# A change to a kernel

A Trainium2 kernel in raw Bass. Each change is traced through the code before it is run; then its result is given, and at the end why.

## The inputs

The reference program's inputs, by name, type and shape:

~~~text
x: float32 [4, 512, 256]
ctx_1024: float32 [4, 512, 256]
itok_BxS2_4_31999: int32 [4, 512]
ctxb_2048x64: float32 [4, 512, 64]
mask_1xS2_bf0: bool [1, 512]
L0_xattn_m_norm_w: float32 [256]
L0_xattn_in_proj_w: float32 [256, 1288]
L0_xattn_conv_w: float32 [768, 4]
L0_xattn_conv_b: float32 [768]
L0_xattn_dt_bias: float32 [8]
L0_xattn_A_log: float32 [8]
L0_xattn_D_skip: float32 [8]
L0_xattn_gnorm_w: float32 [512]
L0_xattn_out_proj_w: float32 [512, 256]
L0_xattn_ca_ln_w: float32 [256]
L0_xattn_ca_ln_b: float32 [256]
L0_xattn_Wq: float32 [256, 256]
L0_xattn_Wk: float32 [256, 256]
L0_xattn_Wv: float32 [256, 256]
L0_xattn_Wo: float32 [256, 256]
L1_xattn_W_q: float32 [256, 128]
L1_xattn_W_k: float32 [256, 128]
L1_xattn_W_v: float32 [256, 128]
L1_xattn_W_o: float32 [128, 256]
L1_xattn_w1: float32 [256, 256]
L1_xattn_b1: float32 [256]
L1_xattn_w2: float32 [256, 256]
L1_xattn_b2: float32 [256]
L2_xattn_q_norm_g: float32 [256]
L2_xattn_q_norm_b: float32 [256]
L2_xattn_kv_norm_g: float32 [256]
L2_xattn_kv_norm_b: float32 [256]
L2_xattn_Wq: float32 [256, 256]
L2_xattn_Wk: float32 [256, 256]
L2_xattn_Wv: float32 [256, 256]
L2_xattn_Wo: float32 [256, 256]
L2_xattn_bo: float32 [256]
L3_xattn_A: float32 [64, 64]
L3_xattn_Bmat: float32 [256, 64]
L3_xattn_Cmat: float32 [64, 256]
L3_xattn_W_in: float32 [256, 256]
L3_xattn_b_in: float32 [256]
L3_xattn_W_qkv: float32 [768, 256]
L3_xattn_b_qkv: float32 [768]
L3_xattn_W_o: float32 [256, 256]
L3_xattn_b_o: float32 [256]
L3_xattn_W_prog: float32 [256, 64]
L3_xattn_b_prog: float32 [256]
L3_xattn_g1: float32 [256]
L3_xattn_beta1: float32 [256]
L3_xattn_g2: float32 [256]
L3_xattn_beta2: float32 [256]
~~~

## The kernel

This version passes the check below. Parts that the changes do not touch are left out, as marked.

~~~python
from contextlib import ExitStack
import numpy as np
import concourse.bass as bass
from concourse import mybir
F32 = mybir.dt.float32
BF16 = mybir.dt.bfloat16
I32 = mybir.dt.int32
ALU = mybir.AluOpType
ACT = mybir.ActivationFunctionType
AX = mybir.AxisListType.X
P = 128
NB = 4
T = 512
D = 256
KD = D // P
NCH = T // P
NT = NB * NCH
# ... lines 18 to 24 left out
HM = 8
HP = DI // HM
XBC = DI + 2 * NST
XG = XBC // P
# ... lines 29 to 54 left out
FIRST_QUAD = [min(i for i, (g, _) in enumerate(QUADS) if g == G) for G in range(NS)]
OCTETS = [(G, w) for G, (c, li, b) in enumerate(STAGES) for w in range(LAYERS[li].quads // 2)]
OCTET_AT = {gw: o for o, gw in enumerate(OCTETS)}
# ... lines 58 to 68 left out
def pack_plan():
    sizes = [
        ("ident", P), ("neghalf", 1), ("inv512", 1),
        ("kvg2", KD), ("kvb2", KD), ("g31", KD), ("b31", KD), ("bk3", KD),
        ("mnorm", KD), ("gnorm", 4), ("convw", XG * CONV), ("convb", XG), ("dtb", HM), ("alog", HM), ("dskip", HM),
# ... lines 74 to 80 stand in the diff
        ("wq3", KD * 256), ("wo3", KD * 256), ("bq3", KD), ("bo3", 256),
        ("win3", KD * 256), ("bin3", KD), ("bmat3", KD * S3), ("g32", KD), ("b32", KD),
        ("at3", S3), ("cmat3", 256),
# ... lines 84 to 91 left out
CUTS = [0] + [PLAN[name][0] for name in ("wk0", "wv0", "inw", "wq0")] + [NPACK]
def after_steps(li):
    step = dict(rd=0, rdT=1, on=2, wo=2, add=3)
# ... lines 95 to 116 left out
def build(nc, x, ctx_in, probs, maskf, pack, kd, vd, out):
    with ExitStack() as stack:
        def sb(name, shape, dt=F32):
            return stack.enter_context(nc.sbuf_tensor(name, shape, dt))
        sems = {}
        def sem(name):
            if name not in sems:
                sems[name] = stack.enter_context(nc.semaphore(name))
            return sems[name]
        W = sb("W", [P, NPACK])
        def w(name, parts=None):
            a, n = PLAN[name]
            v = W[:, a:a + n]
            return v if parts is None else v.rearrange("p (k n) -> p k n", k=parts)
# ... lines 131 to 133 left out
        def wide(ap, n):
            return ap.unsqueeze(2).to_broadcast([P, ap.shape[1], n])
        RES = sb("RES", [P, NT, D])
        res_by_b = RES[:, :, :].rearrange("p (c b) d -> p c b d", b=NB)
        CX = sb("CX", [P, NT, D])
        UTraw = sb("UT", [P, (T + 1) * NB])
# ... lines 140 to 142 left out
        UT = UTraw[0:S3, :].rearrange("p (t b) -> p t b", b=NB)
# ... lines 144 to 149 left out
        negA = sb("negA", [P, HM])
# ... lines 151 to 184 left out
        XT = [(arena[:, 17920:18944] if b == 0 else CX[:, (b - 1) * NCH:b * NCH, :].rearrange("p a d -> p (a d)")
               ).rearrange("p (k t) -> p k t", k=KD) for b in range(NB)]
        dts = UTraw[:, 0:12 * NT * HM].rearrange("p (i a h) -> p i a h", i=12, a=NT)
        Hst = SSraw[:, :].rearrange("p (b n) -> p b n", b=NB)
        a2 = Carve(arena[:, rest:17920])
        class Room:
            def __init__(self, at, seg, i):
                self.y, self.y2, self.xdt, self.zt, self.xr, self.xw, uT = (at.take(DI) for _ in range(7))
                self.uT = uT.rearrange("p (k n) -> p k n", k=4)
                self.seg = seg.rearrange("p (h n) -> p h n", h=HM)
                self.BG = sb(f"BG{i}", [P, 2, P])
                self.st = sb(f"stm{i}", [P, 4])
# ... lines 197 to 203 stand in the diff
        Ks = [kroom.take(KD * T).rearrange("p (g t) -> p g t", g=KD) for _ in range(4)]
        Vs = [a3.take(NCH * D).rearrange("p (k n) -> p k n", k=NCH) for _ in range(4)]
# ... lines 206 to 218 left out
        ps = stack.enter_context(nc.psum_tensor("ps", [P, 8, 512], F32))
        bank = [[ps[:, 4 * s + i, :] for i in range(4)] for s in range(2)]
        psT = ps[:, 4, :]
# ... lines 222 to 227 stand in the diff
            b, at = divmod(k, NCH)
            return None if at == 0 else (b, 2 * (at - 1) + j)
        def number(bg):
            return bg[0] * XG + bg[1]
        def early_out(i):
            at = (ps[:, i // 2, :] if i < 8 else psT if i < 10 else psX[0])
            return at[:, i % 2 * D:i % 2 * D + D]
        warm = sb("warm", [P, 1])
# ... lines 236 to 250 left out
        def _(sp):
# ... lines 252 to 270 left out
            for k in range(NT):
                b, kt = divmod(k, NCH)
                sp.wait_ge(sem("c_dve"), k + 1)
# ... lines 274 to 301 left out
        def _(pool):
# ... lines 303 to 306 left out
            pool.memset(ones_b[:, :], 1.0).then_inc(sem("zeroed"), 1)
            for i in range(NF):
                ins = pool.memset(xpad[i][:, 0:CONV - 1], 0.0)
            ins.then_inc(sem("zeroed"), 1)
# ... lines 311 to 318 left out
            def sum_probs():
                pool.wait_ge(sem("pb_in"), 16)
                nc.gpsimd.tensor_tensor(pbs, pb[:, :, 0, :], pb[:, :, 1, :], ALU.add).then_inc(sem("mod_pb"), 1)
                for i in range(2, NCH):
                    pool.wait_ge(sem("mod_pb"), i - 1)
                    nc.gpsimd.tensor_tensor(pbs, pbs, pb[:, :, i, :], ALU.add).then_inc(sem("mod_pb"), 1)
            def gate_root(k):
# ... lines 326 to 329 left out
                nc.gpsimd.tensor_scalar(t[:, 1:2], t[:, 0:1], 1.0 / DI, 4.0 * EPS, ALU.mult, ALU.add).then_inc(sem("m2_ve"), 1)
# ... lines 331 to 338 left out
            for k in range(NT):
                if k + 2 < NT:
                    c_root(k + 2)
                if k % NCH == NCH - 1 and k + 1 < NT:
# ... lines 343 to 358 stand in the diff
                    norm("pre", 3, 0)
                    norm("pre", 4, 1)
# ... lines 361 to 365 left out
            pool.memset(UT[:, 0, :], 0.0).then_inc(sem("zeroed"), 1)
# ... lines 367 to 382 left out
        def _(act):
            act.wait_ge(sem("par_c"), 16)
            nc.scalar.activation(warm[:, :], col("bk3", 0), ACT.Identity)
            def ctx_ev(k):
                X, s = side[k % 2], k % 2
                act.wait_ge(sem("c_tpn"), k + 1)
# ... lines 389 to 405 left out
            def ctx_values(k):
                act.wait_ge(sem("c_proj"), 4 * k + 3)
                nc.scalar.copy(VS[k % 2][:, 0:384], side[k % 2][0][:, 0:384]).then_inc(sem("c_act"), 1)
            def keep_xT(b):
                act.wait_ge(sem("xt_tp"), 2 * b + 1)
                if b == 0:
                    act.wait_ge(sem("zeroed"), 2)
                nc.scalar.activation(XT[b][:, 0, :], item[0], ACT.Identity, scale=col("mnorm", 0)).then_inc(sem("xt_act"), 1)
            def keep_item(k, j):
# ... lines 415 to 420 left out
                g = f % XG
                nc.scalar.copy(xpad[f % NF][:, CONV - 1:], item[j])
                nc.scalar.activation(acc[f % NF], item[j], ACT.Identity, bias=col("convb", g),
                                     scale=col("convw", g * CONV + CONV - 1)).then_inc(sem("m_fa"), 1)
            def silu(k, j):
# ... lines 426 to 428 left out
                b, g = divmod(f, XG)
                act.wait_ge(sem("m_fc"), (f + 1) * (CONV - 1))
                if f == (NB - 1) * XG:
# ... lines 432 to 434 left out
            for k in range(NT):
# ... lines 436 to 438 left out
                    ctx_ev(k + 1)
                if k == 3:
# ... lines 441 to 449 stand in the diff
                    keep_item(k, 0)
                    keep_item(k, 1)
# ... lines 452 to 454 left out
                if k < NT - 1:
                    keep_item(k, 0)
# ... lines 457 to 464 stand in the diff
                    ins = nc.scalar.activation(first_xT_of[b][:, kk, :], first_bank(b)[:, kk * P:(kk + 1) * P], ACT.Identity,
                                               bias=col("lnb0", kk), scale=col("lng0", kk))
                ins.then_inc(sem("L0_xT"), 1)
            def first_qT(b):
                act.wait_ge(sem("L0_q"), b + 1)
# ... lines 470 to 476 stand in the diff
                r, X = rooms[k % 2], bank[k % 2]
                def intra_weights():
# ... lines 479 to 481 left out
                    for i in range(2):
                        ins = nc.scalar.activation(r.seg[:, 4 * i:4 * i + 4, :].rearrange("p g n -> p (g n)"), X[1 + i], ACT.Exp)
                    ins.then_inc(sem("m_E"), 1)
                if k < NT:
# ... lines 486 to 492 left out
                    nc.scalar.copy(r.BG[:, 0, :], X[0][:, 0:NST])
                    nc.scalar.copy(r.xr, X[3]).then_inc(sem("m_xr"), 1)
                    if k == 0:
                        intra_weights()
                        decays()
                if k:
# ... lines 499 to 501 left out
                    nc.scalar.copy(rooms[(k - 1) % 2].uT.rearrange("p k n -> p (k n)"), bank[(k - 1) % 2][1]).then_inc(sem("m_uT"), 1)
# ... lines 503 to 531 left out
            def keep_last_uT():
                act.wait_ge(sem("m_utp"), NT)
                act.wait_ge(sem("m_out"), NT - 2)
                nc.scalar.copy(rooms[(NT - 1) % 2].uT.rearrange("p k n -> p (k n)"), bank[(NT - 1) % 2][1]).then_inc(sem("m_uT"), 1)
# ... lines 536 to 542 left out
            def evac_xT(name, n, i, g=None, bias=None):
                act.wait_ge(sem(f"{name}_xtp"), n)
                src = psX[i]
                if g is None:
                    nc.scalar.copy(xT[i].rearrange("p k n -> p (k n)"), src[:, 0:D]).then_inc(sem(f"{name}_xT"), 1)
# ... lines 548 to 572 left out
            def chain_of(o, b):
# ... lines 574 to 606 left out
                nc.scalar.copy(UT[:, c * P + 1:(c + 1) * P + 1, b], psX[i][0:S3, 0:P]).then_inc(sem("u_out"), 1)
# ... lines 608 to 629 left out
            def keep_values(Q):
# ... lines 631 to 641 left out
                else:
                    nc.scalar.copy(ov[o % 2][:, q % 2 * P:(q % 2 + 1) * P], psT[:, 0:P]).then_inc(sem("u_cv"), 1)
# ... lines 644 to 678 left out
        def _(dve):
            def mask_parts():
                nc.vector.tensor_scalar(m_tmp[:, 0, :], m_row[:, :].bitcast(I32), -1e9, None, ALU.mult).then_inc(sem("mod_dve"), 1)
# ... lines 682 to 684 left out
                nc.vector.tensor_tensor(m_tmp[:, 1, :], m_tmp[:, 0, :], m_part[:, 0, :], ALU.subtract).then_inc(sem("mod_dve"), 1)
# ... lines 686 to 688 left out
                nc.vector.tensor_tensor(m_tmp[:, 2, :], m_tmp[:, 1, :], m_part[:, 1, :], ALU.subtract).then_inc(sem("mod_dve"), 1)
                dve.wait_ge(sem("mod_dve"), 5)
                nc.vector.tensor_copy(m_part[:, 2, :], m_tmp[:, 2, :]).then_inc(sem("mod_dve"), 1)
            def mod_rows():
                dve.wait_ge(sem("mod_mm"), 2)
                nc.vector.tensor_tensor(cm[S3:, :], item[0][S3:S3 + NB, 0:D], w("bprog3")[S3:S3 + NB, :],
                                        ALU.add).then_inc(sem("mod_dve"), 1)
            own = dict(stats=0, sums=0)
            def norm_stats(kind, n, i, src):
# ... lines 698 to 702 left out
                nc.vector.tensor_scalar(st[i][:, 8:9], st[i][:, 7:8], EPS, None, ALU.add).then_inc(sem(f"{kind}_ve"), 1)
            def norm_rows(kind, n, i, src, dst):
                dve.wait_ge(sem(f"{kind}_rs"), n)
                nc.vector.tensor_scalar(dst, src, st[i][:, 6:7], st[i][:, 9:10], ALU.subtract,
                                        ALU.mult).then_inc(sem(f"{kind}_nrm"), 1)
            def ctx_norm(k):
# ... lines 709 to 711 left out
                if k >= 2:
                    dve.wait_ge(sem("c_tpn"), k - 1)
# ... lines 714 to 722 left out
            def ctx_values(k):
# ... lines 724 to 726 left out
                dve.wait_ge(sem("c_act"), k + 1)
                if k == 0:
                    dve.wait_ge(sem("par_v"), 16)
                nc.vector.tensor_tensor(VS[s][:, 640:896], X[1][:, 256:512], w("bv3"), ALU.add).then_inc(sem("c_dve"), 1)
            def x_square(k):
# ... lines 732 to 739 left out
                if c == NCH - 1:
                    dve.wait_ge(sem("x_ss"), k + 1)
                    nc.vector.tensor_scalar(stx[:, 1, b, :], stx[:, 0, b, :], 1.0 / D, EPS, ALU.mult,
                                            ALU.add).then_inc(sem("x_ve"), 1)
# ... lines 744 to 748 left out
            def keep_xT(b):
                dve.wait_ge(sem("xt_tp"), 2 * b + 2)
                nc.vector.tensor_scalar(XT[b][:, 1, :], item[1], col("mnorm", 1), None, ALU.mult).then_inc(sem("xt_dve"), 1)
            def conv(k, j):
# ... lines 753 to 756 left out
                dve.wait_ge(sem("m_fa"), f + 1)
                for i in range(CONV - 1):
                    if i:
                        dve.wait_ge(sem("m_fc"), f * (CONV - 1) + i)
                    nc.vector.scalar_tensor_tensor(acc[f % NF], xpad[f % NF][:, i:i + T], col("convw", g * CONV + i),
                                                   acc[f % NF], ALU.mult, ALU.add).then_inc(sem("m_fc"), 1)
            def out_weights():
                dve.wait_ge(sem("par1"), 16)
                for k in range(4):
                    ins = nc.vector.tensor_scalar(w("outw", 4)[:, k, :], w("outw", 4)[:, k, :], col("gnorm", k), None, ALU.mult)
                ins.then_inc(sem("weights"), 1)
            def late_weights():
                dve.wait_ge(sem("par_late"), 16)
                nc.vector.tensor_scalar(at2[0:S3, 0:S3], W[0:S3, PLAN["at3"][0]:PLAN["at3"][0] + S3], 0.5, None, ALU.mult)
                nc.vector.tensor_scalar(bq3[:, :], w("bq3"), L3.scale, None, ALU.mult)
                nc.vector.tensor_scalar(half16q[:, :], w("half16"), L1.scale, None, ALU.mult)
                nc.vector.tensor_copy(cm[0:S3, :], W[0:S3, PLAN["cmat3"][0]:PLAN["cmat3"][0] + D]).then_inc(sem("weights"), 1)
            d = lambda k: dts[:, k, :, :]
            def time_steps(b):
                dve.wait_ge(sem("m_dt0"), b + 1)
                ins = nc.vector.tensor_tensor(dts[:, 0, b::NB, :], item[0][:, 0:NCH * HM].rearrange("p (c h) -> p c h", c=NCH),
                                              w("dtb").unsqueeze(1).to_broadcast([P, NCH, HM]), ALU.add)
# ... lines 779 to 815 stand in the diff
            ctx_norm(1)
            dve.wait_ge(sem("early_in"), 32)
            nc.vector.tensor_scalar(keep, keep.bitcast(I32), -1.0, 1.0, ALU.mult, ALU.add)
# ... lines 819 to 821 left out
            dve.wait_ge(sem("zeroed"), 2)
            for k in range(NT):
# ... lines 824 to 840 left out
                if k == NT - 2:
                    softplus_series()
# ... lines 843 to 848 stand in the diff
                if at == NCH - 1 and b + 1 < NB:
                    x_square(NCH * (b + 1) + at)
# ... lines 851 to 857 left out
                    out_weights()
            def first_stats(b):
# ... lines 860 to 865 stand in the diff
                if k == 1:
                    dve.wait_ge(sem("m_silu"), NB * XG)
                if k == NT // 2:
                    late_weights()
                if k == NT - 1:
                    first_rows(0)
                    first_rows(1)
                if k < NT:
                    dve.wait_ge(sem("m_xr"), k + 1)
                    nc.vector.tensor_tensor(r.BG[:, 1, :], X[0][:, P:2 * P], w("tri_le"), ALU.mult).then_inc(sem("m_M"), 1)
# ... lines 876 to 883 stand in the diff
                        dve.wait_ge(sem("m_intra"), k - 1)
                    nc.vector.tensor_tensor(hv(r.xdt), hv(r.xr), wide(dts[:, 10, k, :], HP), ALU.mult).then_inc(sem("m_xdt"), 1)
                    if k >= 2:
                        dve.wait_ge(sem("m_utp"), k - 1)
                    if c:
# ... lines 889 to 891 left out
                        nc.vector.tensor_tensor(hv(r.y), hv(X[1]), wide(dec[:, 0, k, :], HP), ALU.mult).then_inc(sem("m_y"), 1)
                    dve.wait_ge(sem("m_zt"), k + 1)
                    nc.vector.scalar_tensor_tensor(r.zt, r.zt, 1.0, X[3], ALU.add, ALU.mult).then_inc(sem("m_zs"), 1)
                    dve.wait_ge(sem("m_xD"), k + 1)
                    if c:
                        dve.wait_ge(sem("m_y"), Y_AT[k] + 1)
                        nc.vector.tensor_tensor(r.y, r.y, r.y2, ALU.add).then_inc(sem("m_y"), 1)
                if k:
                    dve.wait_ge(sem("m2_rs"), k)
                    dve.wait_ge(sem("m_out"), k)
                    nc.vector.scalar_tensor_tensor(RES[:, k - 1, :], bank[(k - 1) % 2][0][:, 0:D],
                                                   rooms[(k - 1) % 2].st[:, 2:3], RES[:, k - 1, :],
                                                   ALU.mult, ALU.add).then_inc(sem("m_x1"), 1)
# ... lines 905 to 909 left out
                if k < NT:
# ... lines 911 to 913 left out
                    nc.vector.tensor_tensor(r.y, r.y if c else r.y2, X[2], ALU.add).then_inc(sem("m_y"), 1)
                    dve.wait_ge(sem("m_y"), Y_AT[k + 1] - 1)
                    dve.wait_ge(sem("m_zs"), k + 1)
                    nc.vector.tensor_tensor(r.y, r.y, r.zt, ALU.mult).then_inc(sem("m_y"), 1)
                    if 0 < c < NCH - 1:
                        dve.wait_ge(sem("m_xw"), k + 1)
                        nc.vector.tensor_tensor(hv(r.xdt), hv(Hst[:, b, :]), wide(dec[:, 2, k, :], HP), ALU.mult).then_inc(sem("m_Hd"), 1)
# ... lines 921 to 927 left out
                    elif k < FT:
                        dve.wait_ge(sem("m_Hd"), k - NB + 1)
                        dve.wait_ge(sem("m_state"), k + 1)
                        nc.vector.tensor_tensor(Hst[:, b, :], r.xdt, X[3], ALU.add).then_inc(sem("m_H"), 1)
            q, X = rooms[(NT - 1) % 2], bank[(NT - 1) % 2]
            def last_sum():
                dve.wait_ge(sem("m2_rs"), NT)
                dve.wait_ge(sem("m_out"), NT)
                nc.vector.scalar_tensor_tensor(RES[:, NT - 1, :], X[0][:, 0:D], q.st[:, 2:3], RES[:, NT - 1, :],
                                               ALU.mult, ALU.add).then_inc(sem("m_x1"), 1)
# ... lines 938 to 945 left out
            def add(dst, src, other, name, n):
                nc.vector.tensor_tensor(dst, src, other, ALU.add).then_inc(sem(name), 1)
# ... lines 948 to 951 left out
            def chain_of(o, b):
# ... lines 953 to 959 left out
                nc.vector.reciprocal(rden[:, :], den[:, u0 % 32:u0 % 32 + 8]).then_inc(sem("rd"), 1)
# ... lines 961 to 967 left out
                else:
                    nc.vector.tensor_copy(rdw.rearrange("p (h n) -> p h n", h=8), wide(rden[:, :], 32)).then_inc(sem("rdw"), 1)
# ... lines 970 to 972 left out
                if l.dh == 16:
                    nc.vector.tensor_tensor(oT[i][:, wq, :], ov[o % 2][:, 0:P], X[:, D:D + P], ALU.mult).then_inc(sem("on"), 1)
                else:
                    nc.vector.tensor_tensor(oT[i][:, 0:2, :].rearrange("p a n -> p (a n)"), ov[o % 2], X[:, D:],
                                            ALU.mult).then_inc(sem("on"), 1)
# ... lines 978 to 994 left out
                if li == 2:
                    nc.vector.tensor_tensor(orows[i], X[:, D:2 * D], w("bo2"), ALU.add).then_inc(sem("L2_pre"), 1)
# ... lines 997 to 1005 left out
            def silu_step(c, j):
                n = c * P + j
                dve.wait_ge(sem("r_th"), n + 1)
                nc.vector.scalar_tensor_tensor(R2[0:S3, j + 1, :], th3[:, :], 1.0, psR[0:S3, NB * j:NB * (j + 1)],
                                               ALU.add, ALU.mult).then_inc(sem("r_r"), 1)
# ... lines 1011 to 1029 left out
            def keep_odd_values(Q):
# ... lines 1031 to 1036 left out
                nc.vector.scalar_tensor_tensor(ov[o % 2][:, 0:P], psT[:, 0:P], col("half16", 1), ov[o % 2][:, 0:P], ALU.mult,
                                               ALU.add).then_inc(sem("u_cv"), 1)
            def keep_turned(Q, a):
# ... lines 1040 to 1042 left out
                nc.vector.tensor_copy(PT[:, (4 * Q + a) % 8, :, :].rearrange("p k n -> p (k n)"),
                                      ps[:, a, :]).then_inc(sem("u_ev_dve"), 1)
# ... lines 1045 to 1071 left out
            nc.vector.tensor_scalar(R2[0:S3, 0, :], R2[0:S3, 0, :], 0.5, None, ALU.mult).then_inc(sem("e_half"), 1)
            for i in range((NCH - 1) * NB):
                dve.wait_ge(sem("o_mm"), (i | 1) + 1)
                nc.vector.tensor_tensor(RES[:, i, :], RES[:, i, :], early_out(i), ALU.add).then_inc(sem("o_row"), 1)
            dve.wait_ge(sem("e_r"), P)
            nc.vector.tensor_tensor(SS[0:S3, T - P:, :], R2[0:S3, 1:, :], UT[:, T - P + 1:, :], ALU.add).then_inc(sem("e_half"), 1)
            for b in range(NB):
                dve.wait_ge(sem("o_mm"), (NCH - 1) * NB + b + 1)
                row = RES[:, (NCH - 1) * NB + b, :]
                nc.vector.tensor_tensor(row, row, ps[:, b, 0:D], ALU.add).then_inc(sem("o_row"), 1)
        @block.tensor
        def _(pe):
            mm = nc.tensor.matmul
# ... lines 1085 to 1099 left out
            inw = w("inw", KD)
            def ctx_turn(k):
                X = side[k % 2]
                if k >= 2:
                    pe.wait_ge(sem("c_act"), k - 1)
# ... lines 1105 to 1108 left out
                turn(X[0][:, D:2 * D], cn[k % 2], KD).then_inc(sem("c_tpn"), 1)
            def ctx_keys(k):
                X, s = side[k % 2], k % 2
                pe.wait_ge(sem("c_ev"), k + 1)
                if k >= 2:
                    pe.wait_ge(sem("c_dve"), k - 1)
# ... lines 1115 to 1129 left out
            def items(k, j):
                b, at = divmod(k, NCH)
                if at == 0:
                    if k:
                        pe.wait_ge(sem("m_fa"), b * XG + j - 1)
# ... lines 1135 to 1147 left out
                else:
                    pe.wait_ge(sem("m_fa"), f - 1)
# ... lines 1150 to 1153 left out
                g = f % XG
                for kk in range(KD):
                    ins = mm(item[j], inw[:, kk, DI + g * P:DI + (g + 1) * P], XT[b][:, kk, :], start=kk == 0, stop=kk == KD - 1)
                ins.then_inc(sem("m_in"), 1)
            def time_steps(b):
                pe.wait_ge(sem("m_fa"), b * XG + 1)
                for c in range(NCH):
                    for kk in range(KD):
# ... lines 1162 to 1167 stand in the diff
                    ctx_turn(k + 1)
                if k == NT - 1:
# ... lines 1170 to 1175 stand in the diff
                if k < NT - 1:
                    items(k, 1)
                if k % NCH == 1:
                    time_steps(k // NCH)
                if k == 2:
                    pe.wait_ge(sem("m_fa"), 3)
                    pe.wait_ge(sem("mod_pb"), NCH - 1)
                    for b in range(NB):
                        ins = mm(item[0][0:S3, b:b + 1], pbs[:, b, :], w("inv512"), start=True, stop=True)
                    ins.then_inc(sem("mod_mm"), 1)
                if k == 3:
# ... lines 1187 to 1201 stand in the diff
            def first_q(b):
                pe.wait_ge(sem("L0_xT"), b + 1)
                proj_T(first_bank(b)[:, D:], "wq0", first_xT_of[b], L0.groups).then_inc(sem("L0_q"), 1)
            for k in range(NT):
                r, X = rooms[k % 2], bank[k % 2]
                if k == 1:
                    pe.wait_ge(sem("m_dec"), 1)
                    pe.wait_ge(sem("c_dve"), NT)
                    pe.wait_ge(sem("m_fa"), NB * XG)
                c, b = divmod(min(k, NT - 1), NB)
# ... lines 1212 to 1224 stand in the diff
                        pe.wait_ge(sem("m_silu"), XG * (k + 1))
                    for g in range(4):
                        nc.tensor.transpose(X[3][:, g * P:(g + 1) * P], xs[:, g, part], ident)
                    nc.tensor.transpose(X[0][:, 0:P], xs[:, 4, part], ident)
                    mm(X[0][:, P:2 * P], xs[:, 4, part], xs[:, 5, part], start=True, stop=True).then_inc(sem("m_rows"), 1)
# ... lines 1230 to 1234 left out
                if k < NT:
                    pe.wait_ge(sem("m_E"), k + 1)
                    if c:
                        pe.wait_ge(sem("m_H"), k - NB + 1)
                        mm(X[1], xs[:, 5, part], Hst[:, b, :], start=True, stop=True).then_inc(sem("m_z"), 1)
                if k > FT:
                    turn_last_rows()
                if k < NT:
                    pe.wait_ge(sem("m_xr"), k + 1)
                    for kk in range(KD):
                        ins = mm(X[3], XT[b][:, kk, part], inw[:, kk, 0:DI], start=kk == 0, stop=kk == KD - 1)
                    ins.then_inc(sem("m_z"), 1)
                if k:
                    pe.wait_ge(sem("m_uT"), k)
                    proj(bank[(k - 1) % 2][0][:, 0:D], "outw", rooms[(k - 1) % 2].uT, D, 4).then_inc(sem("m_out"), 1)
                if k == NT - 1:
# ... lines 1251 to 1253 left out
                        first_turn(b)
                    for b in FIRST_AT[NT - 2]:
                        first_q(b)
                    pe.wait_ge(sem("m_zs"), NT - 1)
                if k < NT:
                    pe.wait_ge(sem("m_M"), 2 * k + 2)
                    pe.wait_ge(sem("m_xdt"), k + 1)
                    for h in range(HM):
                        ins = mm(X[2][:, h * HP:(h + 1) * HP], r.seg[:, h, :], r.xdt[:, h * HP:(h + 1) * HP], start=True,
                                 stop=True)
                    ins.then_inc(sem("m_intra"), 1)
                    if k < FT:
                        pe.wait_ge(sem("m_xw"), k + 1)
                        pe.wait_ge(sem("m_zs"), k + 1)
                        mm(X[3], r.BG[:, 0, :], r.xw, start=True, stop=True).then_inc(sem("m_state"), 1)
# ... lines 1269 to 1277 left out
            def last_out():
                pe.wait_ge(sem("m_uT"), NT)
                proj(bank[(NT - 1) % 2][0][:, 0:D], "outw", rooms[(NT - 1) % 2].uT, D, 4).then_inc(sem("m_out"), 1)
# ... lines 1281 to 1294 left out
            def chain_of(o, b):
# ... lines 1296 to 1340 left out
                for kk in range(KD):
                    ins = mm(X[0:S3, 0:P], w("bmat3", KD)[:, kk, :], hT[i][:, kk, :], start=kk == 0, stop=kk == KD - 1)
                ins.then_inc(sem("u_u"), 1)
                if c + 1 < NCH:
# ... lines 1345 to 1351 stand in the diff
            def last_preload(part):
                a3 = PLAN["at3"][0]
                weight = W[0:S3, a3:a3 + S3]
                at = (NCH - 1) * P
                if part == 0:
                    pe.wait_ge(sem("r_last"), NCH - 1)
                    pe.wait_ge(sem("u_out"), NB * NCH - 1)
                    mm(psR[0:S3, :], weight, UT[:, at:at + P, :].rearrange("p t b -> p (t b)"),
                       start=True, stop=True, skip_group_check=True).then_inc(sem("e_pre"), 1)
                else:
                    pe.wait_ge(sem("u_out"), NB * NCH)
                    mm(psR[0:S3, NB:].rearrange("p (t b) -> p t b", b=NB)[:, :, NB - 1], weight, UT[:, at + 1:at + P, NB - 1],
                       start=False, stop=True, skip_group_check=True)
            def early_outs(h):
                for i in EARLY_OUT.get(h, ()):
# ... lines 1367 to 1372 left out
                    mm(early_out(i), SS[:, c * P:(c + 1) * P, b], cm[:, :], start=True, stop=True).then_inc(sem("o_mm"), 1)
# ... lines 1374 to 1389 left out
            def scores(Q):
# ... lines 1391 to 1401 left out
                for g in range(4):
                    rows = slice(32 * g, 32 * g + 32)
                    ins = mm(ps[:, g, :], qT[b][rows, q, :], Ks[G % 4][rows, l.key_group(q), :], start=True, stop=l is not L0)
                if l is L0:
                    for g in range(4):
                        rows = slice(32 * g, 32 * g + 3)
                        ins = mm(ps[:, g, :], ones_b[rows, :], m_rows[rows, :], start=False, stop=True)
                ins.then_inc(sem("u_s"), 1)
            def turn_weights(Q, a):
# ... lines 1411 to 1418 left out
                turn((ps[:, 0, :], ps[:, 1, :], psT, psT)[a], Pr[:, a, :], NCH).then_inc(sem("u_tp"), 1)
# ... lines 1420 to 1476 left out
            for b in range(NB):
                mm(ps[:, b, 0:D], SS[:, T - P:, b], cm[:, :], start=True, stop=True).then_inc(sem("o_mm"), 1)
def kernel(**inputs):
# ... lines 1480 to 1488 left out
    def rows(v):
# ... lines 1490 to 1496 left out
    vals = {
# ... lines 1498 to 1504 left out
        "bk3": chan(bqkv[D:2 * D]), "bv3": rows(bqkv[2 * D:]),
        "tri_le": (i[:, None] <= i[None, :]).astype(np.float32),
        "tri_gt": (i[:, None] > i[None, :]).astype(np.float32),
        "ones": np.ones((P, P), np.float32),
        "inw": parts(a("L0_xattn_in_proj_w")), "mnorm": chan(a("L0_xattn_m_norm_w")),
        "gnorm": chan(a("L0_xattn_gnorm_w")),
        "convw": parts(a("L0_xattn_conv_w")), "convb": chan(a("L0_xattn_conv_b")),
        "dtb": rows(a("L0_xattn_dt_bias")), "alog": rows(a("L0_xattn_A_log")), "dskip": rows(a("L0_xattn_D_skip")),
        "outw": parts(a("L0_xattn_out_proj_w")),
# ... lines 1514 to 1517 left out
        "b1": chan(a("L1_xattn_b1")), "b2": rows(a("L1_xattn_b2")),
        "wq2": parts(a("L2_xattn_Wq")), "wo2": parts(a("L2_xattn_Wo")),
        "qg2": chan(a("L2_xattn_q_norm_g")), "qb2": chan(a("L2_xattn_q_norm_b")), "bo2": rows(a("L2_xattn_bo")),
        "wq3": parts(wqkv[:D].T), "wo3": parts(a("L3_xattn_W_o").T), "bq3": chan(bqkv[:D]),
        "bo3": rows(a("L3_xattn_b_o")),
        "win3": parts(a("L3_xattn_W_in").T), "bin3": chan(a("L3_xattn_b_in")), "bmat3": parts(a("L3_xattn_Bmat")),
        "g32": chan(a("L3_xattn_g2")), "b32": chan(a("L3_xattn_beta2")),
# ... lines 1525 to 1530 stand in the diff
    }
    pack = np.zeros((P, NPACK), np.float32)
    for name, (first, n) in PLAN.items():
        pack[:, first:first + n] = vals[name]
    mask = np.zeros((T, 4), np.uint8)
    mask[:, 0] = a("mask_1xS2_bf0").reshape(-1).view(np.uint8)
    nc = bacc.Bacc("TRN2", target_bir_lowering=False, num_devices=1)
    arrays, aps = {}, []
    for name, arr in (("x", a("x")), ("ctx", a("ctx_1024")), ("probs", a("ctxb_2048x64")),
                      ("mask", mask.view(np.int32).reshape(-1)), ("pack", pack)):
        arr = np.ascontiguousarray(arr)
# ... lines 1542 to 1549 left out
~~~

## The check

Each version is built for the chip and then run in the instruction-level simulator with its race detector on. The run must end, and the outputs must be finite and agree with the reference within bounds. A version can fail by a data race, a semaphore race, a deadlock, NaN or inf, wrong values, a read of memory that it has not written, or a refusal by the build. The simulator fills memory that was never written with NaN and refuses most reads of bytes that still belong to an earlier tile.

## Change 1, to the kernel above

~~~diff
--- before.py
+++ after.py
@@ -74,7 +74,7 @@
         ("wk0", KD * 256), ("wk1", KD * 128), ("wk2", KD * 256), ("wk3", KD * 256),
         ("wv0", KD * 256), ("wv1", KD * 128), ("wv2", KD * 256), ("wv3", KD * 256),
         ("wprog3", 256), ("bprog3", 256), ("bv3", 256),
-        ("inw", KD * 1288), ("tri_le", P), ("tri_gt", P), ("ones", P), ("outw", 4 * 256),
+        ("inw", KD * 1288), ("tri_le", P), ("tri_gt", P), ("ones", P), ("head8", HM), ("outw", 4 * 256),
         ("wq0", KD * 256), ("wo0", KD * 256), ("lng0", KD), ("lnb0", KD),
         ("wq1", KD * 128), ("wo1", 256), ("w1", KD * 256), ("w2", KD * 256), ("b1", KD), ("b2", 256),
         ("wq2", KD * 256), ("wo2", 2 * 256), ("qg2", KD), ("qb2", KD), ("bo2", 256),
@@ -197,7 +197,11 @@
         seg0 = a2.take(HM * P)
         seg1 = a2.take(HM * P)
         rooms = [Room(Carve(W[:, PLAN["wk0"][0]:PLAN["wprog3"][0]]), seg0, 0), Room(a2, seg1, 1)]
-        dAm = sb("dAm", [P, HM, P])
+        dAm = sb("dAm", [P, 2, HM, P], BF16)
+        cs_parts = CX[:, 3 * NCH:, :].rearrange("p a d -> p (a d)").bitcast(BF16).rearrange("p (v k n) -> p v k n", v=2, k=NT)
+        ident_b = UTraw[:, 0:P].bitcast(BF16)[:, 0:P]
+        cs_i = UTraw[:, P:5 * P].bitcast(BF16).rearrange("p (m n) -> p m n", m=NT // 2)
+        cs_j = UTraw[:, 5 * P:9 * P].bitcast(BF16).rearrange("p (m n) -> p m n", m=NT // 2)
         dec = sb("dec", [P, 3, NT, HM])
         a3 = Carve(arena[:, :])
         kroom = Carve(W[:, PLAN["wk0"][0]:PLAN["bv3"][0]])
@@ -222,6 +226,7 @@
         psX = [ps[:, 5, :], ps[:, 6, :]]
         psR = ps[:, 7, :]
         ident = w("ident")
+        cs_T = [ps[:, n, :].bitcast(BF16).rearrange("p (m n) -> p m n", m=NT // 2) for n in (0, 7, 1)]
         side = [[ps[:, 3 * s + i, :] for i in range(3)] for s in range(2)]
         item = [ps[:, 6, :], ps[:, 7, :]]
         def item_of(k, j):
@@ -343,16 +348,24 @@
                     x_root(k // NCH + 1)
                 if k == 0:
                     sum_probs()
-            def masked_dA(k):
-                nc.gpsimd.tensor_tensor(dAm[:, :, :], w("tri_le").unsqueeze(1).to_broadcast([P, HM, P]),
-                                        wide(dts[:, 11, k, :], P), ALU.mult).then_inc(sem("m_dAm"), 1)
-            pool.wait_ge(sem("m_soft"), 19)
+                if k == NT - 3:
+                    pool.wait_ge(sem("c_tpn"), NT)
+                    pool.memset(cs_parts[:, :, :, :], 0.0).then_inc(sem("zeroed"), 1)
+                    pool.wait_ge(sem("zeroed"), 3)
+                    pool.memset(cs_parts[:, 0, :, 32:56], -1.0)
+                    pool.memset(cs_parts[:, 1, :, 0:24], 1.0).then_inc(sem("zeroed"), 1)
+            def head_rows(m):
+                nc.gpsimd.tensor_tensor(dAm[:, m % 2, :, :], cs_j[:, m, :].unsqueeze(1).to_broadcast([P, HM, P]),
+                                        wide(w("head8"), P), ALU.mult).then_inc(sem("m_dAm"), 1)
             pool.wait_ge(sem("par1"), 16)
-            masked_dA(0)
+            pool.wait_ge(sem("m_steps"), 24)
+            head_rows(0)
+            pool.wait_ge(sem("m_steps"), 25)
+            head_rows(1)
             for k in range(NT):
-                if k + 1 < NT:
+                if k % 2 and k + 3 < NT:
                     pool.wait_ge(sem("m_rows"), 2 * k + 1)
-                    masked_dA(k + 1)
+                    head_rows((k + 3) // 2)
                 if k == NT - 2:
                     norm("pre", 1, 0)
                 if k == NT - 1:
@@ -441,9 +454,9 @@
                     act.wait_ge(sem("mod_mm"), 1)
                     nc.scalar.copy(pmT[:, :], item[0][0:S3, 0:NB]).then_inc(sem("mod_pmT"), 1)
                 if k == NT - 2:
-                    act.wait_ge(sem("m_soft"), 3)
-                    nc.scalar.activation(dts[:, 3, :, :], dts[:, 2, :, :], ACT.Exp).then_inc(sem("m_exp"), 1)
-                    nc.scalar.activation(negA[:, :], w("alog"), ACT.Exp).then_inc(sem("m_exp"), 1)
+                    act.wait_ge(sem("m_steps"), 3)
+                    nc.scalar.activation(dts[:, 3, :, :], dts[:, 2, :, :], ACT.Exp).then_inc(sem("m_steps_act"), 1)
+                    nc.scalar.activation(negA[:, :], w("alog"), ACT.Exp).then_inc(sem("m_steps_act"), 1)
                 if k:
                     silu(k - 1, 0)
                 if k == NT - 1:
@@ -457,8 +470,12 @@
                 if k:
                     silu(k - 1, 1)
                 ctx_values(k)
+            act.wait_ge(sem("m_steps"), 23)
+            nc.scalar.copy(cs_parts[:, 1, :, 32:56], cs_parts[:, 0, :, 0:24]).then_inc(sem("m_steps_act"), 1)
             silu(NT - 1, 0)
             silu(NT - 1, 1)
+            act.wait_ge(sem("m_cs"), 4)
+            nc.scalar.copy(cs_i[:, :, :], cs_T[0][:, :, :]).then_inc(sem("m_steps_act"), 1)
             def first_xT(b):
                 act.wait_ge(sem("L0_xtp"), b + 1)
                 for kk in range(KD):
@@ -470,7 +487,7 @@
                 nc.scalar.activation(qT[b][:, 0:L0.quads, :].rearrange("p q n -> p (q n)"), first_bank(b)[:, D:2 * D], ACT.Copy,
                                      scale=L0.scale).then_inc(sem("L0_qT"), 1)
             def decays():
-                act.wait_ge(sem("m_decs"), 1)
+                act.wait_ge(sem("m_cs"), 1)
                 nc.scalar.activation(dec[:, :, :, :].rearrange("p g k n -> p (g k n)"), item[0][:, 0:3 * NT * HM],
                                      ACT.Exp).then_inc(sem("m_dec"), 1)
             for k in range(NT):
@@ -779,37 +796,47 @@
                 ins.then_inc(sem("m_dt"), 1)
             def softplus_front():
                 dve.wait_ge(sem("m_dt"), NB)
-                nc.vector.tensor_scalar(d(1), d(0), 0.0, None, ALU.max).then_inc(sem("m_soft"), 2)
-                dve.wait_ge(sem("m_soft"), 2)
-                nc.vector.scalar_tensor_tensor(d(2), d(1), -2.0, d(0), ALU.mult, ALU.add).then_inc(sem("m_soft"), 1)
+                nc.vector.tensor_scalar(d(1), d(0), 0.0, None, ALU.max).then_inc(sem("m_steps"), 2)
+                dve.wait_ge(sem("m_steps"), 2)
+                nc.vector.scalar_tensor_tensor(d(2), d(1), -2.0, d(0), ALU.mult, ALU.add).then_inc(sem("m_steps"), 1)
             def softplus_series():
-                dve.wait_ge(sem("m_exp"), 1)
-                nc.vector.tensor_scalar(d(4), d(3), 2.0, None, ALU.add).then_inc(sem("m_soft"), 1)
-                dve.wait_ge(sem("m_soft"), 4)
-                nc.vector.reciprocal(d(9), d(4)).then_inc(sem("m_soft"), 1)
-                dve.wait_ge(sem("m_soft"), 5)
-                nc.vector.tensor_tensor(d(5), d(3), d(9), ALU.mult).then_inc(sem("m_soft"), 1)
-                dve.wait_ge(sem("m_soft"), 6)
-                nc.vector.tensor_tensor(d(6), d(5), d(5), ALU.mult).then_inc(sem("m_soft"), 1)
-                dve.wait_ge(sem("m_soft"), 7)
-                nc.vector.tensor_scalar(d(7), d(6), 1.0 / 19, None, ALU.mult).then_inc(sem("m_soft"), 1)
-                series(0, 4)
-            def series(a, b):
-                for n, q in tuple(enumerate((17, 15, 13, 11, 9, 7, 5, 3)))[a:b]:
-                    dve.wait_ge(sem("m_soft"), n + 8)
-                    nc.vector.scalar_tensor_tensor(d(7), d(7), 1.0 / q, d(6), ALU.add, ALU.mult).then_inc(sem("m_soft"), 1)
+                dve.wait_ge(sem("m_steps_act"), 1)
+                nc.vector.tensor_scalar(d(4), d(3), 2.0, None, ALU.add).then_inc(sem("m_steps"), 1)
+                dve.wait_ge(sem("m_steps"), 4)
+                nc.vector.reciprocal(d(9), d(4)).then_inc(sem("m_steps"), 1)
+                dve.wait_ge(sem("m_steps"), 5)
+                nc.vector.tensor_tensor(d(5), d(3), d(9), ALU.mult).then_inc(sem("m_steps"), 1)
+                dve.wait_ge(sem("m_steps"), 6)
+                nc.vector.tensor_tensor(d(6), d(5), d(5), ALU.mult).then_inc(sem("m_steps"), 1)
+                dve.wait_ge(sem("m_steps"), 7)
+                nc.vector.tensor_scalar(d(7), d(6), 1.0 / 19, None, ALU.mult).then_inc(sem("m_steps"), 1)
+                for n, q in enumerate((17, 15, 13, 11, 9, 7, 5, 3)):
+                    dve.wait_ge(sem("m_steps"), n + 8)
+                    nc.vector.scalar_tensor_tensor(d(7), d(7), 1.0 / q, d(6), ALU.add, ALU.mult).then_inc(sem("m_steps"), 1)
             def softplus():
-                series(4, 8)
-                dve.wait_ge(sem("m_soft"), 16)
-                nc.vector.scalar_tensor_tensor(d(8), d(7), 1.0, d(5), ALU.add, ALU.mult).then_inc(sem("m_soft"), 1)
-                dve.wait_ge(sem("m_soft"), 17)
-                nc.vector.scalar_tensor_tensor(d(10), d(8), 2.0, d(1), ALU.mult, ALU.add).then_inc(sem("m_soft"), 1)
-                dve.wait_ge(sem("m_exp"), 2)
-                nc.vector.tensor_scalar(negA[:, :], negA[:, :], -1.0, None, ALU.mult).then_inc(sem("m_exp"), 1)
-                dve.wait_ge(sem("m_exp"), 3)
-                dve.wait_ge(sem("m_soft"), 18)
+                dve.wait_ge(sem("m_steps"), 16)
+                nc.vector.scalar_tensor_tensor(d(8), d(7), 1.0, d(5), ALU.add, ALU.mult).then_inc(sem("m_steps"), 1)
+                dve.wait_ge(sem("m_steps"), 17)
+                nc.vector.scalar_tensor_tensor(d(10), d(8), 2.0, d(1), ALU.mult, ALU.add).then_inc(sem("m_steps"), 1)
+                dve.wait_ge(sem("m_steps_act"), 2)
+                nc.vector.tensor_scalar(negA[:, :], negA[:, :], -1.0, None, ALU.mult).then_inc(sem("m_steps_act"), 1)
+                dve.wait_ge(sem("m_steps_act"), 3)
+                dve.wait_ge(sem("m_steps"), 18)
                 nc.vector.tensor_tensor(d(11), d(10), negA[:, :].unsqueeze(1).to_broadcast([P, NT, HM]),
-                                        ALU.mult).then_inc(sem("m_soft"), 1)
+                                        ALU.mult).then_inc(sem("m_steps"), 1)
+            def decay_parts():
+                cs = item[0][:, 0:NT * HM].rearrange("p (k h) -> p k h", k=NT)
+                part = lambda i: cs_parts[:, 0, :, HM * i:HM * i + HM]
+                nc.vector.tensor_copy(ident_b, ident)
+                dve.wait_ge(sem("m_cs"), 1)
+                dve.wait_ge(sem("zeroed"), 4)
+                nc.vector.tensor_copy(part(0), cs).then_inc(sem("m_steps"), 1)
+                dve.wait_ge(sem("m_steps"), 20)
+                nc.vector.tensor_tensor(d(9), cs, part(0), ALU.subtract).then_inc(sem("m_steps"), 1)
+                dve.wait_ge(sem("m_steps"), 21)
+                nc.vector.tensor_copy(part(1), d(9)).then_inc(sem("m_steps"), 1)
+                dve.wait_ge(sem("m_steps"), 22)
+                nc.vector.tensor_tensor(part(2), d(9), part(1), ALU.subtract).then_inc(sem("m_steps"), 1)
             dve.wait_ge(sem("cin0"), 16)
             dve.wait_ge(sem("par_c"), 16)
             ctx_norm(0)
@@ -843,6 +870,7 @@
                 if k == NT - 1:
                     softplus()
                     ctx_keys(k)
+                    decay_parts()
                 conv(k, 0)
                 if k == NT - 1:
                     conv(k, 1)
@@ -860,6 +888,10 @@
                 norm_stats("pre", b + 1, b % 2, RES[:, b, :])
             def first_rows(b):
                 norm_rows("pre", b + 1, b % 2, RES[:, b, :], first_nrm[b])
+            dve.wait_ge(sem("m_cs"), 2)
+            nc.vector.tensor_copy(cs_j[:, 0, :], cs_T[2][:, 0, :]).then_inc(sem("m_steps"), 1)
+            dve.wait_ge(sem("m_cs"), 3)
+            nc.vector.tensor_copy(cs_j[:, 1:, :], cs_T[1][:, 1:, :]).then_inc(sem("m_steps"), 1)
             hv = lambda a: a.rearrange("p (h n) -> p h n", h=HM)
             for k in range(NT):
                 r, X, (c, b) = rooms[k % 2], bank[k % 2], divmod(k, NB)
@@ -876,8 +908,8 @@
                     dve.wait_ge(sem("m_M"), 2 * k + 1)
                     if k == 0:
                         dve.wait_ge(sem("m_E"), 1)
-                    nc.vector.tensor_tensor(r.seg, r.seg, r.BG[:, 1, :].unsqueeze(1).to_broadcast([P, HM, P]),
-                                            ALU.mult).then_inc(sem("m_M"), 1)
+                    nc.vector.scalar_tensor_tensor(r.seg, r.seg, 1.0, r.BG[:, 1, :].unsqueeze(1).to_broadcast([P, HM, P]),
+                                                   ALU.min, ALU.mult).then_inc(sem("m_M"), 1)
                     if 2 <= k < FT + 2:
                         dve.wait_ge(sem("m_H"), k - 1)
                     elif k >= 2:
@@ -1162,6 +1194,13 @@
                         ins = mm(item[0][:, c * HM:(c + 1) * HM], XT[b][:, kk, c * P:(c + 1) * P], inw[:, kk, DI + XBC:],
                                  start=kk == 0, stop=kk == KD - 1)
                 ins.then_inc(sem("m_dt0"), 1)
+            def decays():
+                pe.wait_ge(sem("m_fa"), NB * XG - 1)
+                pe.wait_ge(sem("m_steps"), 19)
+                for q, name in enumerate(("tri_le", "tri_gt", "ones")):
+                    ins = mm(item[0][:, q * NT * HM:(q + 1) * NT * HM], w(name), dts[:, 11, :, :].rearrange("p a h -> p (a h)"),
+                             start=True, stop=True)
+                ins.then_inc(sem("m_cs"), 1)
             ctx_turn(0)
             for k in range(NT):
                 if k + 1 < NT:
@@ -1170,6 +1209,8 @@
                     items(k, 0)
                     items(k, 1)
                 ctx_keys(k)
+                if k == NT - 1:
+                    decays()
                 if k < NT - 1:
                     items(k, 0)
                 ctx_values(k)
@@ -1187,15 +1228,20 @@
                     pe.wait_ge(sem("m_fa"), 5)
                     a = PLAN["wprog3"][0]
                     mm(item[0][S3:S3 + NB, 0:D], pmT[:, :], W[0:S3, a:a + D], start=True, stop=True).then_inc(sem("mod_mm"), 1)
+            pe.wait_ge(sem("m_steps_act"), 4)
+            pe.wait_ge(sem("m_fa"), NB * XG)
+            pe.wait_ge(sem("c_act"), NT - 1)
+            pe.wait_ge(sem("c_dve"), NT - 1)
+            for m in range(NT // 2):
+                ins = nc.tensor.transpose(cs_T[1 if m else 2][:, m, :], cs_parts[:, 1, 2 * m:2 * m + 2, :].rearrange("p k n -> p (k n)"), ident_b)
+                if m == 0:
+                    ins.then_inc(sem("m_cs"), 1)
+            ins.then_inc(sem("m_cs"), 1)
+            for m in range(NT // 2):
+                ins = nc.tensor.transpose(cs_T[0][:, m, :], cs_parts[:, 0, 2 * m:2 * m + 2, :].rearrange("p k n -> p (k n)"), ident_b)
+            ins.then_inc(sem("m_cs"), 1)
             pe.wait_ge(sem("c_act"), NT)
-            pe.wait_ge(sem("c_dve"), NT - 1)
-            pe.wait_ge(sem("m_fa"), NB * XG - 1)
             pe.wait_ge(sem("weights"), 1)
-            pe.wait_ge(sem("m_soft"), 19)
-            for q, name in enumerate(("tri_le", "tri_gt", "ones")):
-                ins = mm(item[0][:, q * NT * HM:(q + 1) * NT * HM], w(name), dts[:, 11, :, :].rearrange("p a h -> p (a h)"),
-                         start=True, stop=True)
-            ins.then_inc(sem("m_decs"), 1)
             def first_turn(b):
                 pe.wait_ge(sem("pre_nrm"), b + 1)
                 turn(first_bank(b)[:, 0:D], first_nrm[b], KD).then_inc(sem("L0_xtp"), 1)
@@ -1212,13 +1258,16 @@
                 part = slice(c * P, (c + 1) * P)
                 xs = xc[b]
                 if k < NT:
-                    pe.wait_ge(sem("m_dAm"), k + 1)
+                    pe.wait_ge(sem("m_dAm"), k // 2 + 1)
+                    if k == 0:
+                        pe.wait_ge(sem("m_steps_act"), 5)
                     if k >= 2:
                         pe.wait_ge(sem("m_uT"), k - 1)
                         pe.wait_ge(sem("m_x1"), k - 1)
                         pe.wait_ge(sem("m_H" if k < FT + 2 else "m_zs"), k - 1)
+                    m, rows = k // 2, slice(k % 2 * 64, k % 2 * 64 + 64)
                     for i in range(2):
-                        ins = mm(X[1 + i], w("tri_gt"), dAm[:, 4 * i:4 * i + 4, :].rearrange("p h n -> p (h n)"),
+                        ins = mm(X[1 + i], cs_i[rows, m, :], dAm[rows, m % 2, 4 * i:4 * i + 4, :].rearrange("p h n -> p (h n)"),
                                  start=True, stop=True)
                     ins.then_inc(sem("m_rows"), 1)
                     if k < NB:
@@ -1345,7 +1394,7 @@
                     yield from queries("pre", L0, n + NB, b, next_steps(NEXT, 7), ("u_out", n))
             def preload(c):
                 a3 = PLAN["at3"][0]
-                pe.wait_ge(sem("zeroed"), 3)
+                pe.wait_ge(sem("zeroed"), 5)
                 pe.wait_ge(sem("u_out"), NB * (c + 1))
                 mm(psR, W[0:S3, a3:a3 + P], UT[:, c * P:(c + 1) * P, :].rearrange("p t b -> p (t b)"),
                    start=True, stop=True, skip_group_check=True)
@@ -1525,6 +1574,7 @@
         "at3": half(a("L3_xattn_A").T), "cmat3": half(a("L3_xattn_Cmat")), "wprog3": half(a("L3_xattn_W_prog").T),
         "bprog3": rows(a("L3_xattn_b_prog")),
         "half16": np.stack([i // 16 % 2 == 0, i // 16 % 2 == 1], 1).astype(np.float32),
+        "head8": ((i[:, None] % 8 == np.arange(8)) & (i[:, None] % 32 < 24)).astype(np.float32),
         "neghalf": np.full((P, 1), -0.5, np.float32),
         "inv512": np.full((P, 1), 1.0 / T, np.float32),
         "eyeb": (i[:, None] == S3 + np.arange(NB)[None, :]).astype(np.float32),
~~~

### Trace

1. The hunks, in the diff's order.
 - The pack gains `head8` (8 columns) after `ones`.
 - `dAm` becomes `[P, 2, HM, P]` bf16. `cs_parts` overlays CX rows 12..15. `ident_b`, `cs_i` and `cs_j` overlay UTraw.
 - `cs_T` views banks 0, 7 and 1 as bf16.
 - Pool: `zeroed` gains counts 3 and 4, and `head_rows` replaces `masked_dA`.
 - ACT: `m_soft`/`m_exp` become `m_steps`/`m_steps_act`. Copies into `cs_parts` and `cs_i` are added, and `decays` waits on `m_cs`.
 - DVE: the softplus is renamed, `decay_parts` and two `cs_j` copies are added, and the mask multiply gains `ALU.min` with 1.0.
 - PE: `decays` moves into k = 15, 16 transposes are added, and the segment matmul takes new operands. `preload` waits for `zeroed` 5.
 - The `head8` values are added.

2. Shapes and space. `dAm` stays at 4096 bytes per partition (2·8·128·2). `cs_parts` is 4·256 fp32 = 2048 bf16 = 2·16·64. `cs_i` and `cs_j` are 512 fp32 columns each = 8·128 bf16. A `cs_T` bank is 1024 bf16 = 8·128. All agree, and the pack grows by only 32 bytes per partition.

3. Does `cs_parts` overwrite live context? `XT[3]` is CX rows 8..11, so it is disjoint. Rows 12..15 hold the last context chunks. Pool's memset waits for `c_tpn` 16, which comes after the last normalised chunk has been turned. Pool reaches it at k = 13, after `c_root(15)`, so nothing PE needs for that count is still owed. The -1 and +1 memsets follow `zeroed` 3 and share the increment to 4. UT's memset makes 5, matching `preload`.

4. Do the UTraw overlays hit live `dts`? The areas are `ident_b` in d(0), `cs_i` in d(1)..d(4), and `cs_j` in d(5)..d(8). The last reads of d(1) and d(8) are in the instruction that makes d(10), `m_steps` 18, on which DVE waits. `d(9)` as scratch was last read at count 6. d(10) and d(11) are untouched. Later writes of UT come from ACT after `u_u` matmuls, which PE issues after the k loop has read `cs_i`. No overlap remains.

5. Semaphore counts. DVE takes `m_steps` to 3, 8, 16 and 19; `decay_parts` takes it to 23, and the two `cs_j` copies to 24 and 25. `m_steps_act` goes ACT 1, 2, DVE 3 (after waiting for 2), ACT 4 (after `m_steps` 23), ACT 5. Each change of engine sits behind a wait. PE alone raises `m_cs` 1..4.

6. Can these waits close a cycle at k = 15? XG = 6, so the last items are f = 22 and 23. PE `decays` needs `m_fa` 23, ACT's evacuation of f = 22, and `m_steps` 19, which DVE reaches before `ctx_keys(15)`. `decay_parts` then needs `m_cs` 1 and `zeroed` 4. ACT's wait for 23 precedes `silu(15, 0)`, whose conv follows `decay_parts` on DVE. The chain runs PE, DVE, ACT, PE with no return edge in the printed lines. The waits at the top of `keep_item` are left out.

7. PSUM banks. Bank 6 is free at `m_fa` 23. Banks 0 and 1 are `side[0]`, last used at k = 14 and guarded by `c_act` and `c_dve` 15. Bank 7 is guarded by `m_fa` 24. DVE reads bank 1 after `m_cs` 2 while PE writes bank 7, then bank 7 after 3 while PE writes bank 0. ACT reads bank 0 after 4. The Trainium skill says two engines on one bank × quadrant collide; here they are kept apart.

8. Reuse of those banks. Segment matmuls at k = 0 wait for `m_dAm` 1 (so `m_steps` 24) and `m_steps_act` 5. Bank 7 is next written at k = 1; PE has by then passed `m_M` 2, which DVE raises after its bank-7 copy in a FIFO queue.

9. `dAm` slots. `head_rows(0)` and `(1)` fill slots 0 and 1. At k = 1, `m_rows` 3 means the k = 1 matmuls finished, so `head_rows(2)` may take slot 0. At k = 11, `m_rows` 23 admits `head_rows(7)` into slot 1. At k = 13, 16 < 16 is false. Eight increments meet the largest wait, 8.

10. Operand legality. Both segment operands are bf16 on rows 0..63 or 64..127. The transposes write bf16 with unit step and even runs, the form in which the Trainium skill says each element lands at its own address. Pool touches SBUF only.

11. Does the new product equal the old one? In the old form, lhsT `tri_gt[r, i]` is r > i and the rhs is `tri_le[r, j]`·dA[r]. The output [i, j] is the sum of dA over i < r ≤ j, which for i < j is cs[j] − cs[i], with cs the inclusive sum from the `tri_le` matmul in `item[0][:, 0:128]`.

12. New form, by rows within one 64-row block. `cs_i` comes from v = 0: rows 0..23 are the three cs parts, rows 32..55 are -1 (`memset(cs_parts[:, 0, :, 32:56], -1.0)`). `cs_j` comes from v = 1: rows 0..23 are +1, rows 32..55 are the cs parts. `head8` keeps rows with row % 8 = h and row % 32 < 24. The output [i, j] is therefore cs[i]·1 + (−1)·cs[j] = cs[i] − cs[j], the negative of the old.

13. Is that sign undone elsewhere? `ACT.Exp` reads `X[1 + i]` with no scale. `negA` is exp(alog) times -1, and dt in d(10) is a softplus, so dA < 0. The seg partition is the source time s and its free axis the target t: it is lhsT against `r.xdt`, masked by `tri_le` (s ≤ t). The needed decay is exp(cs[t] − cs[s]) ≤ 1; the code forms exp(cs[s] − cs[t]) ≥ 1. Nothing printed turns it back.

14. Effect of the clamp. For s < t, `ALU.min` with 1.0 cuts the value to 1, so the decay vanishes inside every 128-step chunk. For example, dA = −0.1 per step and t − s = 10 should give 0.37 but gives 1. For s > t, where the clamp was needed, the value is already below 1 and masked to 0. An overflow of Exp to inf would also become 1 before the multiply, so the result stays finite.

15. Weighing. Ordering, banks and counts close on the printed lines. The sign reversal is certain on every schedule and affects all 16 chunks and 8 heads. An inf inside `r.seg` is possible with large decays, but it is clamped before use. The forecast is finite outputs that miss the reference.

Verdict before the run: it gives wrong values (chance of passing: 4 in 100).

### Result

The version produced NaN or inf.

~~~text
NonfiniteError: dt.float32@ps_set+512:[[4096, 128], [1, 512]]_acted has 24377 nonfinite elements, 37.19635009765625%
~~~

## Trying a fix

The message names the ScalarE result for PSUM offset 512, a `[128, 512]` view: bank 1, so `X[1]` at an even k. 24377 of its 65536 elements are nonfinite. Steps 11 to 13 give the sign: the new operands form cs[i] − cs[j], which is positive for i < j because dA < 0, and `ACT.Exp` overflows. `ALU.min` runs on VectorE after that Exp, too late for a result that must be finite. Swapping the signs in the `cs_parts` memsets alone would move the same large positive values to i > j, where the old matmul gave 0. The exponent can be −max(cs[i] − cs[j], 0). Relu before Exp with `scale=-1.0` supplies both sign and bound, with a semaphore between the two ScalarE passes.

~~~diff
--- before.py
+++ after.py
@@ -498,5 +498,10 @@
                         act.wait_ge(sem("m_intra"), k - 1)
                     for i in range(2):
-                        ins = nc.scalar.activation(r.seg[:, 4 * i:4 * i + 4, :].rearrange("p g n -> p (g n)"), X[1 + i], ACT.Exp)
+                        ins = nc.scalar.activation(r.seg[:, 4 * i:4 * i + 4, :].rearrange("p g n -> p (g n)"), X[1 + i], ACT.Relu)
+                    ins.then_inc(sem("m_relu"), 1)
+                    act.wait_ge(sem("m_relu"), k + 1)
+                    for i in range(2):
+                        half_seg = r.seg[:, 4 * i:4 * i + 4, :].rearrange("p g n -> p (g n)")
+                        ins = nc.scalar.activation(half_seg, half_seg, ACT.Exp, scale=-1.0)
                     ins.then_inc(sem("m_E"), 1)
                 if k < NT:
~~~

For i < j, Relu keeps the positive difference and Exp gives exp(cs[j] − cs[i]); for i > j it gives 1, which `tri_le` masks. No exponent is positive, so none overflows. `m_E` still follows every read of the banks. The new count assumes one `intra_weights` call per k, as `m_E` does, and adds one semaphore. Precision of the bf16 parts, or an ordering fault in the overlays that the early stop hid, remains the main risk. Chance of passing: 80 in 100.

The patched version passed the check.

The pass bears out that the exponent's sign and missing upper bound were the fault; it was not run on a chip. The patch cures it and keeps the bf16 segment matmuls, but adds two ScalarE Relu passes and a wait on both before either Exp. One `intra_weights` call per k rested on left-out lines. `ALU.min` with 1.0 should now be redundant; no run tested leaving it out.

## Why change 1 failed

An Exp needs its upper bound on its input, because the check also counts an inf in an intermediate result.

Before the change `tri_gt` × `tri_le` supplied that bound: the sum over i < r ≤ j has only negative terms, and it is empty for i ≥ j. A difference of running sums has no such empty half, so one triangle is positive with either sign.

On a chip the code's clamp would hide the inf, but the reversed sign would still lose the decay: wrong values.

The trace in hindsight. Step 14 went wrong: "An overflow of Exp to inf would also become 1 before the multiply, so the result stays finite." It considered the clamped result only, while the Exp output in `r.seg` is written before DVE's `ALU.min`. Step 15 repeats this with "clamped before use" and ranks wrong values first, though Exp comes earlier than any output comparison.

Steps 11 to 13 did find the reversed sign, which the patched version corrects with `scale=-1.0`. Step 14 called the other triangle the one "where the clamp was needed" without asking what Exp itself would write.

The size of cs is not printed, so the overflow was likely rather than certain from the code: an average |dA| near 0.7 reaches 88 over 127 steps.

One sentence of step 4 is incomplete, though this did not decide the run. It says that later writes of UT come from ACT, while Pool's `pool.memset(UT[:, 0, :], 0.0)` also writes UT, over the first columns of `ident_b`. It follows Pool's wait for `m_rows` 23, by when PE's transposes have read `ident_b`.

To carry over. When a masked sum before an Exp becomes a difference of running sums, check the exponent's sign in both triangles and whether the mask or bound acts before the Exp; a clamp or mask after it cannot stop an intermediate inf that the check counts.
